# A change to a kernel

A Trainium2 kernel in raw Bass. Each change is traced through the code before it is run; then its result is given, and at the end why.

## The inputs

The reference program's inputs, by name, type and shape:

~~~text
x: float32 [8, 256, 256]
cond_64: float32 [8, 64]
fside_16xSxS_0: float32 [16, 256, 256]
mask_BxS_bk0: bool [8, 256]
L0_cond_wt: float32 [8, 256]
L0_cond_wg: float32 [8, 64]
L0_cond_w_gate: float32 [8, 256, 128]
L0_cond_w_up: float32 [8, 256, 128]
L0_cond_w_down: float32 [8, 128, 256]
L0_cond_sw_gate: float32 [256, 256]
L0_cond_sw_up: float32 [256, 256]
L0_cond_sw_down: float32 [256, 256]
L0_ffn_Wg: float32 [256, 8]
L0_ffn_bg: float32 [8]
L0_ffn_W1: float32 [8, 256, 512]
L0_ffn_b1: float32 [8, 512]
L0_ffn_W2: float32 [8, 512, 256]
L0_ffn_b2: float32 [8, 256]
L1_cond_g_in: float32 [256]
L1_cond_null_attn_bias: float32 [16]
L1_cond_Wq: float32 [256, 1024]
L1_cond_Wkv: float32 [256, 128]
L1_cond_Wo: float32 [1024, 256]
L1_cond_g_out: float32 [256]
L1_ffn_gate_w: float32 [16, 256]
L1_ffn_expert_bias: float32 [16]
L1_ffn_w1: float32 [16, 128, 256]
L1_ffn_b1: float32 [16, 128]
L1_ffn_w2: float32 [16, 256, 128]
L1_ffn_b2: float32 [16, 256]
L1_ffn_w3: float32 [16, 128, 256]
L1_ffn_b3: float32 [16, 128]
L1_ffn_sw1: float32 [256, 256]
L1_ffn_sb1: float32 [256]
L1_ffn_sw2: float32 [256, 256]
L1_ffn_sb2: float32 [256]
L1_ffn_sw3: float32 [256, 256]
L1_ffn_sb3: float32 [256]
~~~

## The kernel

This version passes the check below. Parts that the changes do not touch are left out, as marked.

~~~python
from contextlib import ExitStack
import concourse.bass as bass
from concourse import mybir
F32 = mybir.dt.float32
F16 = mybir.dt.float16
I32 = mybir.dt.int32
U32 = mybir.dt.uint32
U8 = mybir.dt.uint8
ALU = mybir.AluOpType
ACT = mybir.ActivationFunctionType
AX_X = mybir.AxisListType.X
P = 128
BATCH, SEQ, DIM = 8, 256, 256
TOKENS = BATCH * SEQ
TT = TOKENS // P
KD = DIM // P
PAIRS = 2 * TOKENS
RING = 4
ROWS = 8
AHEAD = 8
AHEAD_EARLY = 2
BY_GPSIMD = 5
HEADS, DH = 16, 64
QT = SEQ // P
KEYS0, KEYS1 = 1 + P, 1 + SEQ
KEYS = KEYS0 + KEYS1
LN_EPS = 1e-5
HIDDEN_KEY = 1e30
LOWEST = -3e38
NPAIR = HEADS // 2
QUAD = 4
CHUNKS = 2
def slot_tiles(experts):
    return (PAIRS - experts) // P + experts
def live(s0, off, n):
    return not isinstance(s0, int) or 0 <= s0 + off < n
def wait(eng, sem, value):
    if not isinstance(value, int) or value > 0:
        eng.wait_ge(sem, value)
def steps(eng, n, body, lead, lag, first=RING, by=RING):
    lo = max(first, -(-lag // by) * by)
    hi = lo + (n - lead - lo) // by * by
    for s in range(0, lo):
        body(s - s % by, s % by)
    with eng.Fori(lo // by, hi // by) as i:
        for u in range(by):
            body(i * by, u)
    for s in range(hi, n + lag):
        body(s - s % by, s % by)
def one(ap, i):
    return ap[:, bass.ds(i, 1), :].rearrange("p o n -> p (o n)")
class Ring:
    def __init__(self, sem, name, depth=RING):
        self.sems = [sem(f"{name}{r}") for r in range(depth)]
        self.count = [0] * depth
class Use:
    def __init__(self, ring, tiles, dmas=1):
        self.sems, self.dmas = ring.sems, dmas
        self.before = list(ring.count)
        depth = len(ring.sems)
        for r in range(depth):
            ring.count[r] += 16 * dmas * len(range(r, tiles, depth))
        self.after = list(ring.count)
# ... lines 64 to 78 left out
        self.combined = sem(f"{name}_combined")
        self.combine_step = sem(f"{name}_combine_step")
# ... lines 81 to 95 left out
    def __init__(self, sem, name, kept, xT, hT, parts, w_in, w_out, b_in):
        self.xT, self.hT, self.parts, self.w_in, self.w_out, self.b_in = xT, hT, parts, w_in, w_out, b_in
        self.kept = kept
        self.n_parts = parts.shape[2]
        self.h_mm = sem(f"{name}_h_mm")
        self.part_ready = sem(f"{name}_part_ready")
        self.h_leaky = sem(f"{name}_h_leaky") if b_in is None else None
        self.h_ready = sem(f"{name}_h_ready")
        self.y_mm = sem(f"{name}_y_mm")
        self.y_out = sem(f"{name}_y_out")
# ... lines 106 to 121 left out
        self.xn_ready = sem("c_xn_ready")
# ... lines 123 to 125 left out
        self.kT_ready = sem("c_kT_ready")
# ... lines 127 to 144 left out
        self.weighted = sem("c_weighted")
def build(nc, io):
    ctx = ExitStack()
    with ctx:
        def sb(name, shape, dt=F32):
            return ctx.enter_context(nc.sbuf_tensor(name, shape, dt))
        def sem(name):
            return ctx.enter_context(nc.semaphore(name))
        def carve(region, sizes):
            at, parts = 0, []
            for n in sizes:
                parts.append(region[:, at:at + n])
                at += n
            return parts
        x2 = sb("x2", [P, TT, DIM])
# ... lines 160 to 206 left out
        (c_xn, c_xnT, c_qT, c_kT, c_v, c_bm, c_sc, c_p, c_pT, c_oT, c_mp, c_small, c_gat) = carve(
            work, [512, 512, 512, 2 * KEYS1, 128, 2 * KEYS, 2 * KEYS, 2 * KEYS, 768, 2048, KEYS, 32, 1024])
        c_gat = c_gat.rearrange("p (r c n) -> p r c n", r=QT, c=2)
# ... lines 210 to 228 left out
        gates = sb("gates", [P, 2, TT])
# ... lines 230 to 266 left out
        psX = ctx.enter_context(nc.psum_tensor("psX", [P, 512], F32))
        psH = ctx.enter_context(nc.psum_tensor("psH", [P, 2, 512], F32))
        psHT = ctx.enter_context(nc.psum_tensor("psHT", [P, 2, 512], F32))
        psY = ctx.enter_context(nc.psum_tensor("psY", [P, 512], F32))
        psL = ctx.enter_context(nc.psum_tensor("psL", [P, 512], F32))
        psM = ctx.enter_context(nc.psum_tensor("psM", [P, 512], F32))
# ... lines 273 to 279 left out
        y0_dram = nc.dram_tensor("y0_scratch", [TOKENS, DIM], F32, kind="Internal").ap()
        z_dram = nc.dram_tensor("z_scratch", [TOKENS, DIM], F32, kind="Internal").ap()
        def by_tile(dram):
            return dram.rearrange("(t p) d -> t p d", p=P)
        def dram_tile(dram, t):
            return by_tile(dram)[bass.ds(t, 1), :, :].rearrange("o p d -> (o p) d")
# ... lines 286 to 289 left out
        def done_dmas(use, s0, off):
            each, depth = 16 * use.dmas, len(use.sems)
            return (each // depth) * s0 + each * (off // depth + 1) + use.before[off % depth]
        def wait_dma(eng, use, s0, off):
            eng.wait_ge(use.sems[off % RING], done_dmas(use, s0, off))
        def wait_slot_free(eng, use, s0, off):
            wait(eng, use.sems[off % RING], done_dmas(use, s0, off) - 16 * use.dmas)
        def wait_dmas(eng, use):
            for r in range(RING):
                eng.wait_ge(use.sems[r], use.after[r])
# ... lines 300 to 303 left out
        def is_ahead(s0, off):
            return isinstance(s0, int) and ROWS <= s0 + off < ROWS + AHEAD
        def slot_rows(s0, off):
            if is_ahead(s0, off):
                return xs_ahead[:, s0 + off - ROWS, :]
            r = off % ROWS
            return xs[:, r, :] if r < RING else xr[:, r - RING, :]
        def rows_landed(f, s0, off):
            if is_ahead(s0, off):
                pair = (s0 + off - ROWS) // 2
                return f.ahead.sems[pair], f.ahead.after[pair]
            skipped = 0 if isinstance(s0, int) and s0 + off < ROWS else AHEAD // ROWS
            return f.loaded.sems[off % ROWS], done_dmas(f.loaded, s0, off) - 16 * skipped
        def stage(name, experts, src, loads, eps):
            s = Stage(sem, name, experts, src, 16 * loads, eps)
            s.pair_dram = nc.dram_tensor(f"{name}_pairs", [PAIRS + s.NT * P, DIM], F32, kind="Internal").ap()
            s.slots_stored = Use(slots_stored, s.NT)
            s.gathered = Use(gathered, TT) if name != "b" else None
            s.token_stored = Use(tokens_stored, TT) if name == "b" else None
            return s
        def ffn(name, n, hw, hk, kind, st, w_in, w_out, b_in, b_out):
            f = Ffn(sem, name, n, hw, hk, kind, st, w_in, w_out, b_in, b_out)
            f.loaded = Use(rows_gathered, n - AHEAD)
            f.ahead = Use(rows_ahead, AHEAD // 2, dmas=2)
            f.h_read = f.h_ready if kind == "leaky" else f.h_pre
            return f
        A = stage("a", 8, io["x"], 4, 1e-20)
        B = stage("b", 8, y0_dram, 4, 1e-9)
        D = stage("d", 16, z_dram, 7, 1e-10)
# ... lines 333 to 342 left out
        def shared(name, kept, xT, hT, parts, n, w_in, w_out, b_in):
            return Shared(sem, name, kept, xT.rearrange("p (k t) -> p k t", k=KD),
                          hT.rearrange("p (r c t) -> p r c t", r=2, c=CHUNKS), parts.rearrange("p (r n t) -> p r n t", r=2, n=n),
                          w_in, w_out, b_in)
        A.shared = shared("as", A.tokT_ready, a_xT, a_hT, a_parts, 3, a_sgu, a_sdown, None)
        B.shared = None
        D.shared = shared("ds", D.tokT_ready, d_xT, d_hT, d_parts, 2, d_s13, d_s2, d_sb13)
        B.token_ready, D.token_ready = A.combined, sem("d_token_ready")
        A.ffn, B.ffn, D.ffn = fA, fB, fD
        class Experts:
            def __init__(self, eng, f):
                self.eng, self.f = eng, f
                self.registers = [eng.alloc_register(f"{f.name}_expert{r}") for r in range(RING)]
            def fetch(self, s0, o):
                if live(s0, o, self.f.n):
                    self.eng.reg_load(self.registers[o % RING], tile_expert[0:1, bass.ds(s0 + o, 1)])
            def of(self, o):
                return self.eng.snap(self.registers[o % RING], min_val=0, max_val=self.f.st.E - 1)
# ... lines 361 to 385 left out
        def pe_counts(pe, st):
            n = TT * st.E
            pe.wait_ge(st.onehot_ready, 1)
            oh_et = oh16[:, 0:n].rearrange("p (t e) -> p e t", e=st.E)
            pe.matmul(psM[:, 0:n], before16[:, :], oh_et, start=True, stop=True)
            pe.matmul(psM[:, 256:256 + n], ones16[:, :], oh_et, start=True, stop=True).then_inc(st.prefix_done, 1)
        def pe_invert(pe, st):
            eq = eq_tile[:, 0:2 * TT * st.NT].rearrange("p (k a) -> p k a", a=st.NT)
            for k in range(2 * TT):
                if k % QUAD == 0:
                    pe.wait_ge(st.eqrow_ready, k // QUAD + 1)
                c = k // TT
                last = pe.matmul(psL[:, 64 * c:64 * c + st.NT], eq_row[:, k, :], eq[:, k, :], start=(k % TT == 0), stop=(k % TT == TT - 1))
            last.then_inc(st.inv_done, 1)
# ... lines 400 to 412 left out
        def pe_shared_out(pe, sh, q):
            pe.wait_ge(sh.h_ready, CHUNKS * (q + 1))
            for i in range(QUAD):
                t = QUAD * q + i
                wait(pe, sh.y_out, t - 1)
                for c in range(CHUNKS):
                    last = pe.matmul(shared_y[t % 2], sh.hT[:, q % 2, c, i * P:(i + 1) * P], sh.w_out[:, c, :],
                                     start=(c == 0), stop=(c == CHUNKS - 1))
                last.then_inc(sh.y_mm, 1)
# ... lines 422 to 437 left out
        def act_shared(act, sh, kind):
            for i, q in ((0, None), (1, None), (2, 0), (3, None), (4, 1), (5, None), (6, None), (7, 2), (None, 3)):
                if i is not None and not (kind == "leaky" and i >= BY_GPSIMD):
                    act_shared_in(act, sh, i, kind)
                if q is not None:
                    for t in range(QUAD * q, QUAD * q + QUAD):
                        act.wait_ge(sh.y_mm, t + 1)
                        nc.scalar.copy(acc[:, t, :], shared_y[t % 2]).then_inc(sh.y_out, 1)
        def act_shared_in(act, sh, i, kind):
# ... lines 447 to 450 left out
            if i >= BY_GPSIMD:
                nc.scalar.activation(parts[:, 0, :], gate, ACT.Silu, bias=sh.b_in[:, c:c + 1]).then_inc(sh.part_ready, 1)
            elif kind == "leaky":
                nc.scalar.activation(parts[:, 0, :], gate, ACT.Relu).then_inc(sh.part_ready, 1)
                nc.scalar.activation(parts[:, 2, :], gate, ACT.Relu, scale=-0.01).then_inc(sh.part_ready, 1)
                nc.scalar.copy(parts[:, 1, :], up).then_inc(sh.part_ready, 1)
            else:
                nc.scalar.activation(parts[:, 0, :], gate, ACT.Silu, bias=sh.b_in[:, c:c + 1]).then_inc(sh.part_ready, 1)
                nc.scalar.activation(parts[:, 1, :], up, ACT.Identity, bias=sh.b_in[:, CHUNKS + c:CHUNKS + c + 1]
                                     ).then_inc(sh.part_ready, 1)
        def pool_shared_in(pool, sh, i, kind):
            q, c = i // CHUNKS, i % CHUNKS
            parts = sh.parts[:, c, :, :]
            pool.wait_ge(sh.part_ready, sh.n_parts * (i + 1))
            if kind == "leaky":
                pool.tensor_tensor(parts[:, 0, :], parts[:, 0, :], parts[:, 2, :], ALU.subtract).then_inc(sh.h_leaky, 1)
                pool.wait_ge(sh.h_leaky, i + 1)
            wait(pool, sh.y_mm, QUAD * (q - 1))
            pool.tensor_tensor(sh.hT[:, q % 2, c, :], parts[:, 0, :], parts[:, 1, :], ALU.mult).then_inc(sh.h_ready, 1)
        def pool_shared_and_gather(pool, st, kind):
            sh = st.shared
            for i in range(BY_GPSIMD):
                pool_shared_in(pool, sh, i, kind)
            pool_gather_rows(pool, st, 0, ROWS + AHEAD)
        def dve_shared(dve, sh, kind):
            for i in range(BY_GPSIMD, CHUNKS * TT // QUAD):
# ... lines 477 to 480 left out
                if kind == "leaky":
                    dve.wait_ge(sh.h_mm, i + 1)
                    nc.vector.tensor_scalar(act_gate, gate, 0.01, None, ALU.mult).then_inc(sh.h_leaky, 1)
                    dve.wait_ge(sh.h_leaky, BY_GPSIMD + 2 * (i - BY_GPSIMD) + 1)
                    nc.vector.tensor_tensor(act_gate, act_gate, gate, ALU.max).then_inc(sh.h_leaky, 1)
                    dve.wait_ge(sh.h_leaky, BY_GPSIMD + 2 * (i - BY_GPSIMD) + 2)
                    nc.vector.tensor_tensor(hidden, act_gate, up, ALU.mult).then_inc(sh.h_ready, 1)
                else:
                    dve.wait_ge(sh.part_ready, sh.n_parts * BY_GPSIMD + i - BY_GPSIMD + 1)
                    nc.vector.scalar_tensor_tensor(out=hidden, in0=up, scalar=sh.b_in[:, CHUNKS + c:CHUNKS + c + 1], in1=act_gate,
                                                   op0=ALU.add, op1=ALU.mult).then_inc(sh.h_ready, 1)
        def pe_ffn(pe, f):
            experts = Experts(pe, f)
# ... lines 494 to 533 left out
        def load_broadcast(eng, dst, name, s):
            ap = dst.rearrange("p a n -> p (a n)") if dst.ndim == 3 else dst
            eng.dma_start(ap, io[name].to_broadcast([P, io[name].shape[1]])).then_inc(s, 16)
        def act_router(act, st):
            def body(s0, u):
                t = s0 + u
                act.wait_ge(st.tok_turned, t + 1)
                if not st.shared:
                    wait(act, st.logits_done, t - 1)
                dst = st.shared.xT[:, :, bass.ds(t * P, P)] if st.shared else xrT[:, u % 2, :, :]
                nc.scalar.copy(dst, router_x[u % 2]).then_inc(st.tokT_ready, 1)
            steps(act, TT, body, 0, 0)
        def act_ffn(act, f):
            def copy_x(s0, o):
                t, h = s0 + o, o % 2
                act.wait_ge(f.turned, t + 1)
                wait(act, f.h_mm, t - 1)
                nc.scalar.copy(xT[:, h, :, :], ffn_x[h]).then_inc(f.xT_ready, 1)
# ... lines 552 to 615 left out
        def dve_route(dve, st):
            E, NT, n = st.E, st.NT, TT * st.E
            count = [0]
            def done(ins):
                count[0] += 1
                ins.then_inc(st.route_step, 1)
                dve.wait_ge(st.route_step, count[0])
            def te(ap):
                return ap[:, 0:n].rearrange("p (t e) -> p t e", e=E)
            def et(ap):
                return ap[:, 0:n].rearrange("p (e t) -> p e t", e=E)
            def as_te(ap):
                return ap[:, 0:n].rearrange("p (e t) -> p t e", e=E)
            def per_token(ap):
                return ap.unsqueeze(2).to_broadcast([P, TT, E])
# ... lines 631 to 665 left out
            dve.wait_ge(st.prefix_done, 1)
            dve.wait_ge(st.exp_done if st is D else st.exp_wanted, 1)
            within, total = et(psM[:, 0:256]), et(psM[:, 256:512])
            incl = rt_lg[:, 0:n]
# ... lines 670 to 697 left out
            for k in range(0, 2 * TT, QUAD):
                v.tensor_tensor(eq_row[:, k:k + QUAD, :], row_f[:, k:k + QUAD].unsqueeze(2).to_broadcast([P, QUAD, P]),
                                iota_p16[:, :].unsqueeze(1).to_broadcast([P, QUAD, P]), ALU.is_equal).then_inc(st.eqrow_ready, 1)
            dve.wait_ge(st.inv_done, 1)
            done(v.tensor_copy(inv_c[:, :, 0:NT], psL[:, 0:128].rearrange("p (c a) -> p c a", c=2)[:, :, 0:NT]))
# ... lines 703 to 733 left out
            done(v.tensor_tensor(gates[:, 0, :], w1, den, ALU.mult))
            v.tensor_tensor(gates[:, 1, :], w2, den, ALU.mult).then_inc(st.routed, 1)
            dve.wait_ge(st.routed, 4)
        def act_route(act, st):
            n = TT * st.E
            act.wait_ge(st.exp_wanted, 1)
            act_f, scale = {"a": (ACT.Exp, 0.5), "b": (ACT.Exp, 0.2), "d": (ACT.Sigmoid, 1.0)}[st.name]
            src = rt_lg if st is D else rt_sc
            nc.scalar.activation(rt_sc[:, 0:n], src[:, 0:n], act_f, scale=scale).then_inc(st.exp_done, 1)
        def pool_gather_rows(pool, st, first, last):
            f = st.ffn
            if first == 0:
# ... lines 746 to 748 left out
                elif st is D:
                    pool.wait_ge(C.z_stored, 16 * TT)
            for t in range(first, last):
                if t == ROWS + AHEAD_EARLY:
                    pool.wait_ge(st.routed, 4)
                elif t >= ROWS + AHEAD:
                    before = t - ROWS if t >= 2 * ROWS + AHEAD else t - ROWS - AHEAD
                    pool.wait_ge(f.turned, before + 1)
                landed, _ = rows_landed(f, 0, t)
                pool.indirect_dma_start(out=slot_rows(0, t), out_offset=None, in_=st.src,
                                        in_offset=bass.IndirectOffsetOnAxis(ap=inv[:, t:t + 1], axis=0)).then_inc(landed, 16)
        def pool_scatter_rows(pool, st, t):
            if t == 0:
                pool.wait_ge(st.routed, 3)
            pool.wait_ge(st.ffn.y_out, t + 1)
            pool.indirect_dma_start(out=st.pair_dram, out_offset=bass.IndirectOffsetOnAxis(ap=home[:, t:t + 1], axis=0),
                                    in_=ys[:, t % RING, :], in_offset=None).then_inc(st.slots_stored.sems[t % RING], 16)
        def pool_slots(pool, st, between=None):
            sent, behind = 0, ROWS + 4
            for t in range(ROWS + AHEAD, st.NT + behind):
                upto = t - behind if t >= 2 * ROWS + AHEAD else t - ROWS - AHEAD - 3
                for done in range(sent, upto + 1):
                    pool_scatter_rows(pool, st, done)
                sent = max(sent, upto + 1)
                if t < st.NT:
                    pool_gather_rows(pool, st, t, t + 1)
                if between is not None:
                    between(pool, t)
        def pair_rows(st, t):
            pairs = st.pair_dram[0:PAIRS, :].rearrange("(c t p) d -> t p c d", c=2, p=P)
            return pairs[bass.ds(t, 1), :, :, :].rearrange("o p c d -> (o p) c d")
        def sp_combine(sp, st, store):
            def load(s0, u):
                sp.dma_start(gat[:, u, :, :], pair_rows(st, s0 + u)).then_inc(st.gathered.sems[u], 16)
            wait_dmas(sp, st.slots_stored)
            for u in range(RING):
                load(0, u)
            def body(s0, u):
                sp.wait_ge(st.combined, s0 + u + 1)
                store(s0, u)
                if live(s0, u + RING, TT):
                    load(s0 + RING, u)
            steps(sp, TT, body, RING, 0)
        C = Attention(sem, 16 * 6)
        def pe_q(pe, pair, j, b):
            if j == 0:
                pe.wait_ge(C.xnT_ready, 2 * b + 2)
            wait(pe, C.qT_ready, pair)
            for k in range(KD):
                last = pe.matmul(psY[:, 0:SEQ], c_wq[:, k, j * P:(j + 1) * P], c_xnT[:, k, :],
                                 start=(k == 0), stop=(k == KD - 1))
            last.then_inc(C.q_mm, 1)
        def pe_scores(pe, g, h, b, odd):
            pe.wait_ge(C.qT_ready, 8 * b + h // 2 + 1)
            if h == 0:
                pe.wait_ge(C.kT_ready, 2 * b + 2)
            wait(pe, C.score_ready, g - 1)
            q = c_qT[:, (h // 2) % 2, :]
            pe.matmul(psH[:, h % 2, 0:KEYS0], q[:, 0:P], c_kT[odd][:, h % 2, 0:KEYS0], start=True, stop=True)
            pe.matmul(psH[:, h % 2, KEYS0:KEYS], q[:, P:2 * P], c_kT[odd][:, h % 2, :], start=True, stop=True
                      ).then_inc(C.s_mm, 1)
        def pe_turn(pe, g, h, b):
            pe.wait_ge(C.pn_ready, g + 1)
            wait(pe, C.pT_ready[h % 2], 8 * b + h // 2)
            for n, at in enumerate((1, KEYS0 + 1, KEYS0 + 1 + P)):
                last = pe.transpose(psHT[:, h % 2, n * P:(n + 1) * P], c_p[:, h % 2, at:at + P], ident[:, :])
            last.then_inc(C.p_turned, 1)
        def pe_sum(pe, pair, j, b):
            for s in C.pT_ready:
                pe.wait_ge(s, pair + 1)
            if j == 0:
                pe.wait_ge(C.v_ready, b + 1)
            wait(pe, C.o_ready, pair)
            for n, keys, queries in ((0, 0, slice(0, SEQ)), (1, 1, slice(P, SEQ))):
                at = slice(n * SEQ, n * SEQ + queries.stop - queries.start)
                for o in range(2):
                    last = pe.matmul(psL[DH * o:DH * o + DH, queries], c_v[:, keys, :], c_pT[:, o, at],
                                     start=(n == 0), stop=(n == 1))
            last.then_inc(C.pv_mm, 1)
        def pe_out(pe, b):
            pe.wait_ge(C.o_ready, 8 * b + 8)
            wait(pe, C.z_step, 2 * b)
            for i in range(QT):
                for j in range(NPAIR):
                    last = pe.matmul(psM[:, i * DIM:(i + 1) * DIM], c_oT[:, j, i * P:(i + 1) * P], c_wo[:, j, :],
                                     start=(j == 0), stop=(j == NPAIR - 1))
            last.then_inc(C.wo_mm, 1)
        def pe_rows(pe, b):
            pe.wait_ge(C.xn_ready, 2 * b + 2)
            wait(pe, C.v_ready, b)
            for i in range(QT):
                for k in range(KD):
                    last = pe.transpose(rows_x[:, k, i, :], c_xn[:, i, k * P:(k + 1) * P], ident[:, :])
            last.then_inc(C.xn_turned, 1)
        def pe_kv(pe, b):
            pe.wait_ge(C.xnT_ready, 2 * b + 2)
            for k in range(KD):
                pe.matmul(keys_x, c_wkk[:, k, :], c_xnT[:, k, :],
                          start=(k == 0), stop=(k == KD - 1))
            for i in range(QT):
                for k in range(KD):
                    last = pe.matmul(values_x[:, i, :], c_xnT[:, k, i * P:(i + 1) * P], c_wvv[:, k, :],
                                     start=(k == 0), stop=(k == KD - 1))
            last.then_inc(C.kv_mm, 1)
        def pe_batch(pe, b, odd, first, last):
            for h in range(HEADS):
                g = 16 * b + h
                if not (last and h >= 14):
                    pe_scores(pe, g + 2, (h + 2) % HEADS, b + (h + 2) // HEADS, (odd + (h + 2) // HEADS) % 2)
                if h % 2 == 0 and not (last and h >= 12):
                    j = (h + 4) // 2
                    pe_q(pe, 8 * b + j, j % NPAIR, b + j // NPAIR)
                if h == 2 and not first:
                    pe_out(pe, b - 1)
                if h % 2 == 1 and h > 1:
                    pe_sum(pe, 8 * b + h // 2 - 1, h // 2 - 1, b)
                elif h == 1 and not first:
                    pe_sum(pe, 8 * b - 1, NPAIR - 1, b - 1)
                if h == 10 and not last:
                    pe_rows(pe, b + 1)
                if h == 11 and not last:
                    pe_kv(pe, b + 1)
                pe_turn(pe, g, h, b)
        def batches(eng, batch):
            batch(eng, 0, 0, True, False)
            with eng.Fori(0, (BATCH - 2) // 2) as i:
                for u in (1, 2):
                    batch(eng, 2 * i + u, u % 2, False, False)
            batch(eng, BATCH - 1, 1, False, True)
        def pe_attention(pe):
            pe.wait_ge(C.kT_fixed, 8)
            pe_rows(pe, 0)
            pe_kv(pe, 0)
            pe_q(pe, 0, 0, 0)
            pe_q(pe, 1, 1, 0)
            pe_scores(pe, 0, 0, 0, 0)
            pe_scores(pe, 1, 1, 0, 0)
            batches(pe, pe_batch)
            pe_sum(pe, NPAIR * BATCH - 1, NPAIR - 1, BATCH - 1)
            pe_out(pe, BATCH - 1)
        def act_rowsT(act, b):
            act.wait_ge(C.xn_turned, b + 1)
            wait(act, C.q_mm, 8 * b)
            wait(act, C.kv_mm, b)
            for k in range(KD):
                nc.scalar.activation(c_xnT[:, k, :], rows_x[:, k, :, :].rearrange("p i n -> p (i n)"), ACT.Identity,
                                     scale=g_in[:, k:k + 1]).then_inc(C.xnT_ready, 1)
        def act_mask(act, b):
            wait(act, C.bm_ready, 16 * b)
            m = mask8[:, bass.ds(b, 1), :].rearrange("p o n -> p (o n)")
            for dst, src in ((c_mp[:, 1:KEYS0], m[:, 0:P]), (c_mp[:, KEYS0 + 1:KEYS], m)):
                nc.scalar.activation(dst, src, ACT.Copy, scale=-HIDDEN_KEY, bias=HIDDEN_KEY).then_inc(C.mask_ready, 1)
        def act_q(act, pair, j):
            act.wait_ge(C.q_mm, pair + 1)
            wait(act, C.s_mm, 2 * pair - 2)
            nc.scalar.mul(c_qT[:, j % 2, :], psY[:, 0:SEQ], -(float(DH) ** -0.5)).then_inc(C.qT_ready, 1)
        def act_exp(act, g, h):
            act.wait_ge(C.score_ready, g + 1)
            wait(act, C.p_turned, g - 1)
            for i, (a, z) in enumerate(((0, KEYS0), (KEYS0, KEYS))):
                nc.scalar.activation(c_p[:, h % 2, a:z], c_sc[:, h % 2, a:z], ACT.Exp, scale=-1.0,
                                     bias=c_min[:, h % 2, i:i + 1], accum_out=c_sum[:, h % 2, i:i + 1]
                                     ).then_inc(C.p_ready, 1)
        def act_pT(act, g, h, b):
            act.wait_ge(C.p_turned, g + 1)
            wait(act, C.pv_mm, 8 * b + h // 2)
            nc.scalar.copy(c_pT[:, 0, :], psHT[:, 0, 0:3 * P]).then_inc(C.pT_ready[0], 1)
        def act_o(act, pair, j, b):
            act.wait_ge(C.pv_mm, pair + 1)
            if j == 0:
                wait(act, C.wo_mm, b)
            nc.scalar.activation(c_oT[:, j, :], psL[:, 0:SEQ], ACT.Identity, bias=nv2[:, 0:1]).then_inc(C.o_ready, 1)
        def act_batch(act, b, odd, first, last):
            for h in range(HEADS):
                g = 16 * b + h
                if h % 2 == 1:
                    act_pT(act, g - 1, h - 1, b)
                if not (last and h >= 14):
                    act_exp(act, g + 2, (h + 2) % HEADS)
                if h % 2 == 0 and not (last and h >= 12):
                    j = (h + 4) // 2
                    act_q(act, 8 * b + j, j % NPAIR)
                if h == 10 and not last:
                    act_rowsT(act, b + 1)
                if h == 13 and not last:
                    act_mask(act, b + 1)
                if h % 2 == 1 and h > 1:
                    act_o(act, 8 * b + h // 2 - 1, h // 2 - 1, b)
                elif h == 1 and not first:
                    act_o(act, 8 * b - 1, NPAIR - 1, b - 1)
        def act_attention(act):
            act_rowsT(act, 0)
            act_mask(act, 0)
            act_q(act, 0, 0)
            act_q(act, 1, 1)
            act_exp(act, 0, 0)
            act_exp(act, 1, 1)
            batches(act, act_batch)
            act_o(act, 8 * BATCH - 1, NPAIR - 1, BATCH - 1)
        def dve_first(dve, b):
            dve.wait_ge(C.pairs_loaded, 32 * b + 32)
            for i in range(QT):
                row = one(x2[:, :, :], 2 * b + i)
                nc.vector.scalar_tensor_tensor(out=row, in0=c_gat[:, i, 0, :], scalar=gates[:, 0, bass.ds(2 * b + i, 1)], in1=row,
                                               op0=ALU.mult, op1=ALU.add).then_inc(B.combine_step, 1)
        def dve_second(dve, b):
            dve.wait_ge(B.combine_step, 2 * b + 2)
            for i in range(QT):
                row = one(x2[:, :, :], 2 * b + i)
                nc.vector.scalar_tensor_tensor(out=row, in0=c_gat[:, i, 1, :], scalar=gates[:, 1, bass.ds(2 * b + i, 1)], in1=row,
                                               op0=ALU.mult, op1=ALU.add).then_inc(B.combined, 1)
        def dve_row_stats(dve, b):
            for i in range(QT):
                nc.vector.bn_stats(in_stats[:, i, :], one(x2[:, :, :], 2 * b + i)).then_inc(C.stat, 1)
        def dve_row_moments(dve, b):
            for i in range(QT):
                nc.vector.bn_aggr(in_mv[:, i, :], in_stats[:, i, :]).then_inc(C.mom_done, 1)
        def dve_row_variances(dve, b):
            dve.wait_ge(C.mom_done, 2 * b + 2)
            nc.vector.tensor_scalar(in_rstd[:, :], in_mv[:, :, 1:2].rearrange("p i o -> p (i o)"), LN_EPS, None, ALU.add
                                    ).then_inc(C.var_done, 1)
        def dve_rows(dve, b):
            dve.wait_ge(C.rstd_done, b + 1)
            wait(dve, C.xn_turned, b)
            for i in range(QT):
                nc.vector.tensor_scalar(c_xn[:, i, :], one(x2[:, :, :], 2 * b + i), in_mv[:, i, 0:1], in_rstd[:, i:i + 1],
                                        ALU.subtract, ALU.mult).then_inc(C.xn_ready, 1)
        def dve_k(dve, b, odd):
            dve.wait_ge(C.kv_mm, b + 1)
            wait(dve, C.s_mm, 16 * b - 16)
            for o in range(2):
                half = slice(DH * o, DH * o + DH)
                nc.vector.tensor_copy(c_kT[odd][half, o, 1:KEYS1], keys_x[half, :]
                                      ).then_inc(C.kT_ready, 1)
        def dve_v(dve, b):
            dve.wait_ge(C.kv_mm, b + 1)
            wait(dve, C.pv_mm, 8 * b)
            nc.vector.tensor_tensor(c_v, values_x[:, :, 0:DH], nvb[:, :].unsqueeze(1).to_broadcast([P, QT, DH]), ALU.subtract
                                    ).then_inc(C.v_ready, 1)
        def dve_scores(dve, g, h):
            for i, (a, z) in enumerate(((0, KEYS0), (KEYS0, KEYS))):
                last = nc.vector.tensor_tensor_reduce(c_sc[:, h % 2, a:z], psH[:, h % 2, a:z], c_bm[:, h % 2, a:z], 1.0, -LOWEST,
                                                      ALU.add, ALU.min, c_min[:, h % 2, i:i + 1])
            last.then_inc(C.score_ready, 1)
        def dve_scores_wait(dve, g):
            dve.wait_ge(C.s_mm, g + 1)
            dve.wait_ge(C.bm_ready, g + 1)
        def dve_sums(dve, g, h):
            dve.wait_ge(C.p_ready, 2 * g + 2)
            nc.vector.reciprocal(c_rec[:, h % 2, :], c_sum[:, h % 2, :]).then_inc(C.rec_ready, 1)
        def dve_norm(dve, g, h):
            dve.wait_ge(C.rec_ready, g + 1)
            nc.vector.tensor_scalar(c_p[:, h % 2, 1:KEYS0], c_p[:, h % 2, 1:KEYS0], c_rec[:, h % 2, 0:1], None, ALU.mult)
            own = c_p[:, h % 2, KEYS0 + 1:KEYS]
            nc.vector.tensor_scalar(own, own, c_rec[:, h % 2, 1:2], None, ALU.mult).then_inc(C.pn_ready, 1)
        def dve_pT(dve, g, h, b):
            dve.wait_ge(C.p_turned, g + 1)
            wait(dve, C.pv_mm, 8 * b + h // 2)
            nc.vector.tensor_copy(c_pT[:, 1, :], psHT[:, 1, 0:3 * P]).then_inc(C.pT_ready[1], 1)
        def dve_out_stats(dve):
            for i in range(QT):
                nc.vector.bn_stats(out_stats[:, i, :], psM[:, i * DIM:(i + 1) * DIM]).then_inc(C.ao_stat, 1)
        def dve_out_moments(dve):
            for i in range(QT):
                nc.vector.bn_aggr(out_mv[:, i, :], out_stats[:, i, :]).then_inc(C.out_mom, 1)
        def dve_out_variances(dve, b):
            dve.wait_ge(C.out_mom, 2 * b + 2)
            nc.vector.tensor_scalar(out_rstd[:, :], out_mv[:, :, 1:2].rearrange("p i o -> p (i o)"), LN_EPS, None, ALU.add
                                    ).then_inc(C.out_var, 1)
        def dve_out(dve, b):
            dve.wait_ge(C.out_rstd, b + 1)
            for i in range(QT):
                nc.vector.tensor_scalar(one(acc[:, :, :], 2 * b + i), psM[:, i * DIM:(i + 1) * DIM], out_mv[:, i, 0:1],
                                        out_rstd[:, i:i + 1], ALU.subtract, ALU.mult).then_inc(C.z_step, 1)
        def dve_batch(dve, b, odd, first, last):
            for h in range(HEADS):
                g = 16 * b + h
                if h == 9 and not last:
                    dve_rows(dve, b + 1)
                if h == 4 and not first:
                    dve.wait_ge(C.wo_mm, b)
                if h == 5 and not first:
                    dve.wait_ge(C.ao_stat, 2 * b)
                if h == 5 and not last:
                    dve.wait_ge(B.combined, 2 * b + 4)
                if h == 6 and not last:
                    dve.wait_ge(C.stat, 2 * b + 4)
                if not (last and h >= 14):
                    dve_scores_wait(dve, g + 2)
                if not (last and h >= 15):
                    dve_sums(dve, g + 1, (h + 1) % HEADS)
                if not (last and h >= 14):
                    dve_scores(dve, g + 2, (h + 2) % HEADS)
                if h == 13 and not last:
                    dve_k(dve, b + 1, 1 - odd)
                if h == 4 and not first:
                    dve_out_stats(dve)
                if h == 5 and not first:
                    dve_out_moments(dve)
                if h == 5 and not last:
                    dve_row_stats(dve, b + 1)
                if h == 6 and not last:
                    dve_row_moments(dve, b + 1)
                if h % 2 == 1:
                    dve_pT(dve, g, h, b)
                if not (last and h >= 15):
                    dve_norm(dve, g + 1, (h + 1) % HEADS)
                if h == 1 and not first:
                    dve_v(dve, b)
                if h == 5 and not first:
                    dve_out_variances(dve, b - 1)
                if h == 8 and not first:
                    dve_out(dve, b - 1)
                if not last:
                    if h == 6:
                        dve_row_variances(dve, b + 1)
        def dve_attention(dve):
            dve.wait_ge(fB.y_out, B.NT)
            for k in c_kT:
                nc.vector.memset(k[DH:P, 0, :], 0.0).then_inc(C.kT_fixed, 1)
                nc.vector.memset(k[0:DH, 1, :], 0.0).then_inc(C.kT_fixed, 1)
                nc.vector.tensor_copy(k[0:DH, 0, 0:1], nk2[0:DH, :]).then_inc(C.kT_fixed, 1)
                nc.vector.tensor_copy(k[DH:P, 1, 0:1], nk2[DH:P, :]).then_inc(C.kT_fixed, 1)
            dve.wait_ge(x_loaded, 16)
            dve_first(dve, 0)
            dve_second(dve, 0)
            dve.wait_ge(B.combined, 2)
            dve_row_stats(dve, 0)
            dve.wait_ge(C.stat, 2)
            dve_row_moments(dve, 0)
            dve_row_variances(dve, 0)
            dve_rows(dve, 0)
            dve_k(dve, 0, 0)
            dve_v(dve, 0)
            for g in range(2):
                dve_scores_wait(dve, g)
                dve_scores(dve, g, g)
            dve_sums(dve, 0, 0)
            dve_norm(dve, 0, 0)
            batches(dve, dve_batch)
            dve.wait_ge(C.wo_mm, BATCH)
            dve_out_stats(dve)
            dve.wait_ge(C.ao_stat, TT)
            dve_out_moments(dve)
            dve_out_variances(dve, BATCH - 1)
            dve_out(dve, BATCH - 1)
        def pool_bm(pool, b, g, h):
            if h == 0:
                pool.wait_ge(C.mask_ready, 2 * b + 2)
            wait(pool, C.score_ready, g - 1)
            pool.tensor_tensor(c_bm[:, h % 2, :], c_mp, c_bias[:, h, :], ALU.subtract).then_inc(C.bm_ready, 1)
        def pool_pairs(pool, b, i, c):
            if i == 0 and c == 0:
                pool.wait_ge(C.pairs_loaded, 32 * b + 32)
            row, result, n = one(x2[:, :, :], 2 * b + i), c_gat[:, i, c, :], 4 * b + 2 * i + c - 4
            pool.tensor_tensor(result, result, gates[:, c, bass.ds(2 * b + i, 1)].to_broadcast([P, DIM]), ALU.mult
                               ).then_inc(C.weighted, 1)
            pool.wait_ge(C.weighted, n + 1)
            if c == 1:
                pool.wait_ge(B.combine_step, 2 * b + i + 1)
            pool.tensor_tensor(row, row, result, ALU.add).then_inc(B.combined if c else B.combine_step, 1)
        def pool_row_rstd(pool, b):
            pool.wait_ge(C.var_done, b + 1)
            pool.tensor_tensor(in_rstd[:, :], in_rstd[:, :], minus_half[:, 0:QT], ALU.pow).then_inc(C.rstd_done, 1)
        def pool_add_bias(pool, b):
            pool.wait_ge(C.xn_ready, 2 * b + 2)
            for i in range(QT):
                row = one(x2[:, :, :], 2 * b + i)
                pool.tensor_tensor(row, row, d_sb2[:, :], ALU.add).then_inc(C.x_biased, 1)
        def pool_out_rstd(pool, b):
            pool.wait_ge(C.out_var, b + 1)
            pool.tensor_tensor(out_rstd[:, :], out_rstd[:, :], minus_half[:, 0:QT], ALU.pow).then_inc(C.out_rstd, 1)
        def pool_out(pool, b):
            pool.wait_ge(C.z_step, 2 * b + 2)
            for i in range(QT):
                row = one(acc[:, :, :], 2 * b + i)
                pool.tensor_tensor(row, row, g_out[:, :], ALU.mult).then_inc(D.token_ready, 1)
        def pool_batch(pool, b, odd, first, last):
            for h in range(HEADS):
                g = 16 * b + h
                if h == 9:
                    pool_add_bias(pool, b)
                if h < 2 * QT and not last:
                    pool_pairs(pool, b + 1, h // 2, h % 2)
                if not (last and h >= 14):
                    pool_bm(pool, b + (h + 2) // HEADS, g + 2, (h + 2) % HEADS)
                if h == 6 and not first:
                    pool_out_rstd(pool, b - 1)
                if h == 7 and not last:
                    pool_row_rstd(pool, b + 1)
                if h == 11 and not first:
                    pool_out(pool, b - 1)
        def pool_biases(pool, t):
            n = t - RING - 20
            if n == 0:
                pool.wait_ge(C.loaded, C.loads)
            if n in (0, 1):
                a = (0, KEYS0)[n]
                pool.tensor_copy(c_bias[:, :, a:a + 1].rearrange("p h o -> p (h o)"), nullb[:, :]).then_inc(C.bias_ready, 1)
            elif n in (2, 4):
                a = (1, KEYS0 + 1 + P)[(n - 2) // 2]
                own = c_bias[:, :, a:a + P]
                pool.affine_select(out=own, in_=own, compare_op=ALU.is_ge, fill=-HIDDEN_KEY, base=0,
                                   pattern=[[0, HEADS], [-1, P]], channel_multiplier=1).then_inc(C.bias_ready, 1)
        def pool_attention(pool):
            for a in (0, KEYS0):
                pool.memset(c_mp[:, a:a + 1], 0.0).then_inc(C.bias_ready, 1)
            pool.wait_ge(C.bias_ready, 6)
            pool_row_rstd(pool, 0)
            pool_bm(pool, 0, 0, 0)
            pool_bm(pool, 0, 1, 1)
            batches(pool, pool_batch)
            pool_out_rstd(pool, BATCH - 1)
            pool_out(pool, BATCH - 1)
        def sp_pairs(sp, b):
            wait(sp, B.combined, 2 * b)
            for i in range(QT):
                sp.dma_start(c_gat[:, i, :, :], pair_rows(B, 2 * b + i)).then_inc(C.pairs_loaded, 16)
        def sp_store_z(sp, b):
            sp.wait_ge(D.token_ready, 2 * b + 2)
            for i in range(QT):
                sp.dma_start(dram_tile(z_dram, 2 * b + i), one(acc[:, :, :], 2 * b + i)).then_inc(C.z_stored, 16)
        def sp_load_d(sp):
            sp.wait_ge(fB.y_out, B.NT)
            for dst, name in ((d_w13, "d_w13"), (d_w2, "d_w2"), (d_s13, "d_s13"), (d_s2, "d_s2"), (d_sb13, "d_sb13")):
                sp.dma_start(dst, io[name]).then_inc(D.weights_loaded, 16)
            for dst, name in ((d_b13, "d_b13"), (d_b2, "d_b2")):
                load_broadcast(sp, dst, name, D.weights_loaded)
        def sp_attention(sp):
            wait_dmas(sp, B.slots_stored)
            sp_pairs(sp, 0)
            sp_pairs(sp, 1)
            sp_load_d(sp)
            with sp.Fori(2, BATCH) as b:
                sp_pairs(sp, b)
                sp_store_z(sp, b - 2)
            sp_store_z(sp, BATCH - 2)
            sp_store_z(sp, BATCH - 1)
        def dve_combine(dve, st, tile):
            def body(s0, u):
                t = s0 + u
                wait_dma(dve, st.gathered, s0, u)
                tile(s0, u, t)
            steps(dve, TT, body, 0, 0)
        def weighted(st, c, u, t, dst, base):
            return nc.vector.scalar_tensor_tensor(out=dst, in0=gat[:, u, c, :], scalar=gates[:, c, bass.ds(t, 1)], in1=base,
                                                  op0=ALU.mult, op1=ALU.add)
        block = ctx.enter_context(nc.Block())
        out_stored = Use(tokens_stored, TT)
        first = [(a_wt, "a_wt"), (condT, "condT"), (a_wgT, "a_wgT")]
        def load_all(eng, pairs, s):
            for dst, name in pairs:
                eng.dma_start(dst[:], io[name]).then_inc(s, 16)
        @block.sync
        def _(sp):
# ... lines 1204 to 1211 left out
            def store_y0(s0, u):
                sp.dma_start(dram_tile(y0_dram, s0 + u), xr[:, u, :]).then_inc(B.token_stored.sems[u], 16)
            sp_combine(sp, A, store_y0)
            sp.wait_ge(fB.turned, RING)
            sp.dma_start(x2[:, :, :], x_tiles).then_inc(x_loaded, 16)
            for n, (dst, name) in enumerate(((c_wq, "c_wq"), (c_wkk, "c_wkk"), (c_wvv, "c_wvv"), (c_wo, "c_wo"))):
                sp.wait_ge(fB.turned, 2 * RING + 2 * n)
# ... lines 1219 to 1224 left out
            def store_out(s0, u):
                sp.dma_start(dram_tile(io["out"], s0 + u), xr[:, u, :]).then_inc(out_stored.sems[u], 16)
# ... lines 1227 to 1283 left out
        def _(pe):
            pe.wait_ge(consts_made, n_made)
            pe.wait_ge(first_loaded, 16 * len(first))
            pe_router(pe, A, a_wt)
            pe.wait_ge(cond_step, 1)
# ... lines 1289 to 1313 left out
        def _(dve):
            dve.wait_ge(first_loaded, 16 * len(first))
            for b in range(BATCH):
                last = nc.vector.tensor_scalar(cg[:, b, :], a_wgT[:, :], condT[:, b:b + 1], None, ALU.mult)
# ... lines 1318 to 1325 left out
            def combine_a(s0, u, t):
                wait(dve, B.tok_turned, t - RING + 1)
                wait_slot_free(dve, B.token_stored, s0, u)
                weighted(A, 0, u, t, xr[:, u, :], one(acc[:, :, :], t)).then_inc(A.combine_step, 1)
                dve.wait_ge(A.combine_step, t + 1)
                weighted(A, 1, u, t, xr[:, u, :], xr[:, u, :]).then_inc(A.combined, 1)
            dve_combine(dve, A, combine_a)
            dve.wait_ge(consts_loaded, n_consts)
# ... lines 1334 to 1339 left out
            def add_x(s0, u):
                row = one(acc[:, :, :], s0 + u)
                dve.wait_ge(D.shared.y_out, s0 + u + 1)
                nc.vector.tensor_tensor(row, row, one(x2[:, :, :], s0 + u), ALU.add).then_inc(C.base_ready, 1)
            dve.wait_ge(C.x_biased, TT)
            steps(dve, TT, add_x, 0, 0)
            dve_ffn(dve, fD)
            def combine_d(s0, u, t):
                wait_slot_free(dve, out_stored, s0, u)
                weighted(D, 0, u, t, xr[:, u, :], one(acc[:, :, :], t)).then_inc(D.combine_step, 1)
                dve.wait_ge(D.combine_step, t + 1)
                weighted(D, 1, u, t, xr[:, u, :], xr[:, u, :]).then_inc(D.combined, 1)
            dve.wait_ge(C.base_ready, TT)
            dve_combine(dve, D, combine_d)
def layout(inputs):
    import numpy as np
    def rows(w):
        return np.ascontiguousarray(w.reshape(-1, 128, w.shape[-1]).transpose(1, 0, 2))
    def expert_rows(w):
        e, k, n = w.shape
        return np.ascontiguousarray(w.reshape(e, k // 128, 128, n).transpose(2, 0, 1, 3))
# ... lines 1361 to 1402 left out
def kernel(**inputs):
# ... lines 1404 to 1408 left out
    for name, a in layout(inputs).items():
        arrays[f"in_{name}"] = a
        io[name] = nc.dram_tensor(f"in_{name}", a.shape, mybir.dt.from_np(a.dtype), kind="ExternalInput").ap()
    io["out"] = nc.dram_tensor("out", (TOKENS, DIM), F32, kind="ExternalOutput").ap()
# ... lines 1413 to 1416 left out
~~~

## The check

Each version is built for the chip and then run in the instruction-level simulator with its race detector on. The run must end, and the outputs must be finite and agree with the reference within bounds. A version can fail by a data race, a semaphore race, a deadlock, NaN or inf, wrong values, a read of memory that it has not written, or a refusal by the build. The simulator fills memory that was never written with NaN and refuses most reads of bytes that still belong to an earlier tile. The race detector takes semaphore waits and drains, with what follows from them, as order. Queue order serves between TensorE's matmuls and transposes, except in the row-tile case below; on another engine it does not order a compute instruction's write after an earlier compute instruction's read, whatever the distance. It also counts as data races, when nothing orders them, two engines on one PSUM bank and 32-partition quadrant, reads included; two matmuls from different row tiles of one tiling mode into one bank and quadrant; and two Pool instructions in which different Q7 cores both read or both write the same 16 partitions, the cores being counted from each operand's start partition. A wait on an engine's compute instruction covers its earlier compute instructions. Most reads of SBUF or PSUM bytes last written under another tensor's name are refused, padding included.

## Change 1, to the kernel above

~~~diff
--- before.py
+++ after.py
@@ -866,7 +866,7 @@
                     pe_sum(pe, 8 * b - 1, NPAIR - 1, b - 1)
                 if h == 10 and not last:
                     pe_rows(pe, b + 1)
-                if h == 11 and not last:
+                if h == 13 and not last:
                     pe_kv(pe, b + 1)
                 pe_turn(pe, g, h, b)
         def batches(eng, batch):
@@ -1039,7 +1039,7 @@
                     dve_sums(dve, g + 1, (h + 1) % HEADS)
                 if not (last and h >= 14):
                     dve_scores(dve, g + 2, (h + 2) % HEADS)
-                if h == 13 and not last:
+                if h == 14 and not last:
                     dve_k(dve, b + 1, 1 - odd)
                 if h == 4 and not first:
                     dve_out_stats(dve)
~~~

### Trace

1. The diff.
 - Hunk 1, `pe_batch`: `pe_kv(pe, b + 1)` moves from h=11 to h=13. It reads c_xnT, c_wkk and c_wvv, writes the PSUM views keys_x and values_x, waits on C.xnT_ready and increments C.kv_mm.
 - Hunk 2, `dve_batch`: `dve_k(dve, b + 1, 1 - odd)` moves from h=13 to h=14, at the same place in the loop body. It waits on C.kv_mm and C.s_mm, reads keys_x, writes c_kT[odd] and increments C.kT_ready twice.
 - No shape, allocation or operand changes.

2. Hunk 1, inputs. `pe_kv(1)` begins with `pe.wait_ge(C.xnT_ready, 2 * b + 2)`, which is 4 for b=1. The two increments past 2 come from `act_rowsT(1)` at ACT h=10, which waits for xn_turned 2, q_mm 8 and kv_mm 1. xn_turned 2 comes from `pe_rows(1)` at PE h=10, q_mm 8 from `pe_q` for pair 7 at PE h=10, and kv_mm 1 from the prologue `pe_kv(0)`. Is PE already past all of them at h=13? Yes. Moreover `pe_q(8, 0, 1)` at PE h=12 already waits for xnT_ready 4, so the wait in `pe_kv` at h=13 is met at once.

3. Hunk 1, overwriting c_xnT. Could ACT rewrite c_xnT while the later `pe_kv` reads it? The next writer is `act_rowsT(2)`, which holds `wait(act, C.kv_mm, b)` with b=2. That needs the completion of `pe_kv(1)`, and its place on PE does not matter to the wait. Closed.

4. Hunk 1, the PSUM target. keys_x and values_x are defined in left-out lines, so their banks cannot be named. On the data side, `pe_rows(b+1)` at h=10 waits `C.v_ready, b+1`, so values_x of the previous batch has been read. The preceding `dve_k(b)` comes earlier on DVE than `dve_v(b)`, and a wait on an engine's compute instruction covers its earlier compute instructions. Whether h=13 brings a new neighbour in the same bank is left open, because the bank is not printed.

5. Hunk 2, the consumer of c_kT. `pe_scores` with h == 0 has `pe.wait_ge(C.kT_ready, 2 * b + 2)`. In the first batch (b=0, first=True, last=False), PE h=14 has g=14 and calls `pe_scores(pe, 16, 0, 1, 1)`. This waits qT_ready 9, kT_ready 4 and score_ready 15.
 - kT_ready stands at 2 after `dve_k(dve, 0, 0)` in `dve_attention`; each `dve_k` adds 2. Only `dve_k(1)` brings it to 4.
 - qT_ready 9 needs `act_q(8, 0)` at ACT h=12, which waits q_mm 9 from PE h=12. That is available.

6. Hunk 2, the order on DVE at h=14, b=0. The loop body runs:
 - `dve_scores_wait(dve, g + 2)` with g+2=16, which is `dve.wait_ge(C.s_mm, 17)` and bm_ready 17;
 - `dve_sums` for 15;
 - `dve_scores` for 16;
 - only then `dve_k(dve, 1, 1)`.
 Who supplies s_mm 17? Each `pe_scores` increments s_mm once: g=0 and 1 in the prologue give 2, then PE h=0..13 issue g=2..15, giving 16. The 17th is the increment of `pe_scores(16)`.

7. Is there a way round? `pe_scores(16)` stands at PE h=14 behind `pe.wait_ge(C.kT_ready, 4)`. kT_ready 4 needs `dve_k(1)`, which DVE reaches only after its wait for s_mm 17. C.kT_ready is printed as incremented nowhere else; the separate `C.kT_fixed` counts the memsets. At h=13 the call sat after `dve_scores_wait` for g+2=15 (s_mm 16), which `pe_scores(15)` at PE h=13 meets with the old keys. The cycle is therefore new: DVE waits on PE's score of head 16, and PE waits on DVE's key copy.

8. Would DVE have another stop before this point? At h=13 it waits s_mm 16, from PE h=13, where `pe_scores` precedes `pe_kv`. `dve_pT(13)` waits p_turned 14, from `pe_turn` at PE h=13, after `pe_kv(1)`. `pe_kv(1)` waits only for xnT_ready 4, which step 2 shows to be met. So both engines do arrive at h=14. The others then stall behind them: `act_exp(16)` waits score_ready 17, and `act_pT(14)` waits p_turned 15.

9. Remaining check, the last batch: its `not last` guard skips both calls, but the first batch never ends, so it is not reached.

10. Weighing. The PSUM placement in step 4 is only a possibility resting on unseen lines. The mutual wait at h=14 of batch 0 holds on every schedule, since each engine executes its stream's waits in order. The forecast is that the run stops with DVE waiting for s_mm 17 and PE waiting for kT_ready 4.

Verdict before the run: it deadlocks (chance of passing: 2 in 100).

### Result

The version deadlocked.

~~~text
DeadlockException: Deadlock detected!
simulate(): machine quiescent with 6 timeline(s) still parked — deadlock:
  Core 0: DVE waits for PE, PE waits for DVE.
  The program has branches, so an instruction said to be still to come may never run.
  Core 0: DVE is stuck at I-10674 (EventSemaphore, just before kernel.py:998): c_s_mm (Sem232) is 16 and must be >= 17. PE I-7110 (Matmult, kernel.py:808) would add 1, but comes 2 instructions after I-7108, where PE is stuck; 47 more instructions would add to it.
  Core 0: PE is stuck at I-7108 (EventSemaphore, just before kernel.py:807): c_kT_ready (Sem228) is 2 and must be >= 4. DVE I-10679 (TensorCopy, kernel.py:981) would add 1, but comes 6 instructions after I-10674, where DVE is stuck; 5 more instructions would add to it.
  Core 0: PL is stuck at I-2474 (TensorTensor, kernel.py:1099): c_score_ready (Sem235) is 16 and must be >= 17. DVE I-13005 (ISA, kernel.py:990) would add 1, but comes 5 instructions after I-10674, where DVE is stuck; 47 more instructions would add to it.
  Core 0: SP is stuck at I-12329 (FusedRegOps, just before kernel.py:1170): d_token_ready (Sem210) is 0 and must be >= 2. PL I-2592 (TensorTensor, kernel.py:1125) would add 1, but comes 47 instructions after I-2474, where PL is stuck; 7 more instructions would add to it.
  Core 0: ACT is stuck at I-877 (EventSemaphore, just before kernel.py:909): c_score_ready (Sem235) is 16 and must be >= 17. DVE I-13005 (ISA, kernel.py:990) would add 1, but comes 5 instructions after I-10674, where DVE is stuck; 47 more instructions would add to it.
~~~

## Trying a fix

Steps 6 and 7 found it: DVE stops at c_s_mm 16 of 17, PE at c_kT_ready 2 of 4. At h=14 `dve_k` must precede `dve_scores_wait(dve, g + 2)`; this keeps both moved calls at their new heads and breaks the cycle.

~~~diff
--- before.py
+++ after.py
@@ -1034,4 +1034,6 @@
                 if h == 6 and not last:
                     dve.wait_ge(C.stat, 2 * b + 4)
+                if h == 14 and not last:
+                    dve_k(dve, b + 1, 1 - odd)
                 if not (last and h >= 14):
                     dve_scores_wait(dve, g + 2)
@@ -1040,6 +1042,4 @@
                 if not (last and h >= 14):
                     dve_scores(dve, g + 2, (h + 2) % HEADS)
-                if h == 14 and not last:
-                    dve_k(dve, b + 1, 1 - odd)
                 if h == 4 and not first:
                     dve_out_stats(dve)
~~~

`dve_k(1)` now waits for kv_mm 2, issued at PE h=13 before the stuck wait, and for s_mm 0, which needs no wait. Its two copies raise kT_ready to 4, so PE can supply s_mm 17. The remaining risk is a PSUM bank race from the later `pe_kv`, since the banks of keys_x and values_x are not printed; the kernel's order at h=12 and h=13 makes sharing with psY or psL unlikely. Chance of passing: 92 in 100.

The patched version passed the check.

The run confirms that `dve_k` at the head of h=14 breaks the cycle and that `pe_kv` at h=13 raises no PSUM race; it was not run on a chip. The patch cures the fault with no added wait, and gives up only the change's place for `dve_k` after `dve_scores` for head 16. The forecast's remark on psY and psL guessed at left-out lines; the pass does not name the banks.

## Why change 1 failed

Each engine runs its waits in program order, so a producer must not stand behind a wait that only its own consumer can satisfy. Before the change, the last score wait ahead of the key copy at h=13 was the one for head 15, which PE meets with the old keys. A chip would hang too; the Trainium skill's page on debugging hangs lists an unsatisfiable set of semaphore waits as a usual cause.

The trace in hindsight. Steps 6 and 7 decided it and hold, and the message bears out their counts. The result also settles step 8: both engines do get through h=13. Step 4 rested on left-out lines for the banks of `keys_x` and `values_x`. The failing run stopped in batch 0 and left that open; the patched version keeps `pe_kv` at h=13 and ran through all batches without a reported bank race, so the move brought in no conflicting neighbour there.

To carry over. When a producer call is moved later in its engine's stream, check which waits now precede it on its own engine, and whether the instruction that would satisfy them is itself held behind that producer's semaphore.
